# A change to a kernel

A Trainium2 kernel in raw Bass. Each change is traced through the code before it is run; then its result is given, and at the end why.

## The inputs

From the reference program:

~~~python
kernel_name = 'mk_adaln_attn_ffn_d4_seqx_r8_3d57d4'
~~~

The reference program's inputs, by name, type and shape:

~~~text
x: float32 [8, 256, 128]
cond_1024: float32 [8, 128]
fside_Bx1x1024x16_0: float32 [8, 1, 128, 16]
L0_cond_W1: float32 [128, 128]
L0_cond_b1: float32 [128]
L0_cond_W2: float32 [128, 128]
L0_cond_b2: float32 [128]
L0_attn_Wq: float32 [128, 128]
L0_attn_Wk: float32 [128, 32]
L0_attn_Wv: float32 [128, 32]
L0_attn_Wo: float32 [128, 128]
L0_cond2_Wx: float32 [128, 512]
L0_cond2_Wh: float32 [128, 512]
L0_cond2_b: float32 [512]
L0_ffn_weight: float32 [128, 128]
L0_ffn_bias: float32 [128]
L1_attn_w_qkv: float32 [128, 384]
L1_attn_w_proj: float32 [128, 128]
L1_cond2_router_w: float32 [8, 128]
L1_cond2_router_t_w: float32 [8, 128]
L1_cond2_router_bias: float32 [8]
L1_cond2_sw1: float32 [256, 128]
L1_cond2_sw3: float32 [256, 128]
L1_cond2_sw2: float32 [128, 256]
L1_cond2_rw1: float32 [8, 64, 128]
L1_cond2_rw2: float32 [8, 128, 64]
L1_ffn_Wg: float32 [128, 8]
L1_ffn_W1: float32 [8, 128, 256]
L1_ffn_b1: float32 [8, 256]
L1_ffn_W2: float32 [8, 256, 128]
L1_ffn_b2: float32 [8, 128]
L2_cond_Wx: float32 [128, 512]
L2_cond_Wh: float32 [128, 512]
L2_cond_b: float32 [512]
L2_attn_W_in: float32 [128, 128]
L2_attn_W_k: float32 [256, 128]
L2_attn_W_v: float32 [256, 128]
L2_attn_W_q: float32 [256, 128]
L2_attn_W_beta: float32 [256, 128]
L2_attn_b_beta: float32 [8, 32]
L2_attn_W_out: float32 [128, 256]
L2_cond2_Wx: float32 [128, 128]
L2_cond2_Wh: float32 [128, 128]
L2_cond2_b: float32 [128]
L2_ffn_w_gate: float32 [512, 128]
L2_ffn_w_up: float32 [512, 128]
L2_ffn_w_down: float32 [128, 512]
L3_cond_W: float32 [128, 128]
L3_cond_fc_bias: float32 [128]
L3_attn_Wq: float32 [128, 128]
L3_attn_Wk: float32 [128, 128]
L3_attn_Wv: float32 [128, 128]
L3_attn_Wg: float32 [128, 128]
L3_cond2_Wx: float32 [128, 512]
L3_cond2_Wh: float32 [128, 512]
L3_cond2_b: float32 [512]
L3_ffn_router_w: float32 [8, 128]
L3_ffn_gate_w: float32 [8, 128, 256]
L3_ffn_gate_b: float32 [8, 256]
L3_ffn_up_w: float32 [8, 128, 256]
L3_ffn_up_b: float32 [8, 256]
L3_ffn_down_w: float32 [8, 256, 128]
L3_ffn_down_b: float32 [8, 128]
~~~

## The kernel

This version passes the check below. Parts that the changes do not touch are left out, as marked.

~~~python
from contextlib import ExitStack
import numpy as np
import concourse.bass as bass
from concourse import mybir
F32 = mybir.dt.float32
I32 = mybir.dt.int32
BF16 = mybir.dt.bfloat16
ALU = mybir.AluOpType
ACT = mybir.ActivationFunctionType
AX_X = mybir.AxisListType.X
RMAX = bass.bass_isa.ReduceOp.max
RADD = bass.bass_isa.ReduceOp.add
B, T, D = 8, 256, 128
TOK = B * T
P = 128
CHUNK = 512
NCHUNK = TOK // CHUNK
def high(ap):
    dims = "abcd"[:ap.ndim - 1]
    return ap.bitcast(BF16).rearrange(f"{' '.join(dims)} (n two) -> {' '.join(dims)} two n", two=2)[
        tuple(slice(None) for _ in dims) + (1,)]
# ... lines 22 to 32 left out
            STAGE_SEMAPHORES.append(sem)
        return sem
def clear_stage_semaphores(nc):
    with nc.Block() as block:
        @block.gpsimd
        def _(pool):
            nc.clear_and_free_semaphores(list(STAGE_SEMAPHORES))
            STAGE_SEMAPHORES.clear()
# ... lines 41 to 46 stand in the diff
        gates, both = mem.sb("gates", [P, 4 * B]), mem.sb("both", [P, 2 * B])
        state, out_gate = gates[:, 3 * B:4 * B], mem.sb("out_gate", [P, B])
        half_bias, bias_wide = mem.sb("half_bias", [P, 4]), mem.sb("bias_wide", [P, CHUNK])
        h_ring = mem.sb("h_ring", [P, 2 * LW, B])
        h_rest, h_low = mem.sb("h_rest", [P, B]), mem.sb("h_low", [P, B], BF16)
        w_scaled, w_rest = mem.sb("w_scaled", [P, 4 * P]), mem.sb("w_rest", [P, 4 * P])
        w_part = [mem.sb(f"w_part{n}", [P, 4 * P], BF16) for n in range(3)]
        wx_half = mem.sb("wx_half", [P, 4 * P])
        bank = [mem.ps(f"bank{n}", [P, CHUNK]) for n in range(2)]
        cell_ps = mem.ps("cell_ps", [P, CHUNK])
        tanh_c, state_ps = cell_ps[:, 0:B], cell_ps[:, B:2 * B]
        names = ("bias_half", "bias_wide_ready", "w_split", "wx_ready", "opened", "biased", "table_ready", "gates_psum", "o_psum",
                 "gates_ready", "o_ready", "mul_ready", "cell_ready", "state_ready", "tanh_ready", "h_ready", "rest_ready", "low_ready", "saved")
# ... lines 60 to 63 left out
        PIECES = [(at, 4 * k, 4 * k + 4) for at in range(3) for k in range(4)] + [(3, 0, 6), (3, 6, 11), (3, 11, LW)]
        def ifg(n, lo=0, hi=3):
            w, m = divmod(n, LW)
            return bank[w % 2][:, (3 * m + lo) * B:(3 * m + hi) * B]
        def o_gate(n):
            w, m = divmod(n, LW)
            return bank[1 - w % 2][:, IFG + m * B:IFG + (m + 1) * B]
        by_step = dst.rearrange("p (b t) -> p t b", t=T)
# ... lines 72 to 79 stand in the diff
                nc.gpsimd.tensor_tensor(w_rest[:, :], w_scaled[:, :], w_part[0][:, :], ALU.subtract).then_inc(s["w_split"], 1)
                pool.wait_ge(s["w_split"], 4)
                nc.gpsimd.tensor_copy(w_part[1][:, :], w_rest[:, :]).then_inc(s["w_split"], 1)
                pool.wait_ge(s["w_split"], 5)
                nc.gpsimd.tensor_tensor(w_part[2][:, :], w_rest[:, :], w_part[1][:, :], ALU.subtract).then_inc(s["w_split"], 1)
                for w in range(LWAVES):
                    pool.wait_ge(s["h_ready"], (w + 1) * LW + 1)
                    nc.gpsimd.tensor_scalar(by_step[:, w * LW:(w + 1) * LW, :], h_ring[:, w % 2 * LW:(w % 2 + 1) * LW, :], 0.5, None,
                                            ALU.mult).then_inc(s["saved"], 1)
            @block.tensor
            def _(pe):
                def inputs(w, piece):
                    at, lo, hi = PIECES[piece]
                    g = (FIRST + (OUT_GATE,))[at]
                    if w >= 1:
                        pe.wait_ge(s["o_ready"], (w - 1) * LW + piece + 2)
                    pe.wait_ge(s["biased"], 2 * w + (2 if at == 3 else 1))
                    if at < 3:
                        into = bank[w % 2][:, 0:IFG].rearrange("p (t g b) -> p g t b", g=3, b=B)[:, at, lo:hi, :]
                    else:
                        into = bank[1 - w % 2][:, IFG:CHUNK].rearrange("p (t b) -> p t b", b=B)[:, lo:hi, :]
                    nc.tensor.matmul(into, wx_half[:, g * P:(g + 1) * P], x_b[:, :, w * LW + lo:w * LW + hi].rearrange("p b t -> p t b"),
                                     start=False, stop=False, skip_group_check=True)
                def step_products(n):
                    w, m = divmod(n, LW)
                    h_parts = high(h_ring[:, (n - 1) % (2 * LW), :]), high(h_rest[:, :]), h_low[:, :]
                    if m == BIAS_STEPS[1] + 1 and w + 1 < LWAVES:
                        pe.wait_ge(s["biased"], 2 * (w + 1) + 2)
                    for k in range(3):
                        pe.wait_ge(s[("h_ready", "rest_ready", "low_ready")[k]], n + 1)
                        for at, g in enumerate(FIRST):
                            for part in range(3 - k):
                                last = nc.tensor.matmul(ifg(n, at, at + 1), w_part[part][:, g * P:(g + 1) * P], h_parts[k],
                                                        start=False, stop=(k == 2), skip_group_check=True)
                    last.then_inc(s["gates_psum"], 1)
                    if m == BIAS_STEPS[0] + 1 and w + 1 < LWAVES:
                        pe.wait_ge(s["biased"], 2 * (w + 1) + 1)
                    for k in range(3):
                        for part in range(3 - k):
# ... lines 119 to 134 stand in the diff
            def _(act):
                def write_bias(w, which):
                    if which == 0:
# ... lines 138 to 143 stand in the diff
                    write_bias(0, which)
                act.wait_ge(s["cell_ready"], 1)
                nc.scalar.activation(tanh_c, state, ACT.Tanh).then_inc(s["table_ready"], 1)
                act.wait_ge(s["table_ready"], 1)
                for n in range(T):
                    w, m = divmod(n, LW)
                    act.wait_ge(s["gates_psum"], n + 1)
                    nc.scalar.activation(gates[:, 0:3 * B], ifg(n), ACT.Tanh).then_inc(s["gates_ready"], 1)
                    act.wait_ge(s["o_psum"], n + 1)
                    nc.scalar.activation(out_gate[:, :], o_gate(n), ACT.Tanh).then_inc(s["o_ready"], 1)
                    act.wait_ge(s["cell_ready"], n + 2)
                    nc.scalar.activation(tanh_c, state_ps, ACT.Tanh, scale=0.5).then_inc(s["tanh_ready"], 1)
# ... lines 156 to 158 left out
            def _(dve):
                def split(n):
                    h = h_ring[:, n % (2 * LW), :]
                    dve.wait_ge(s["h_ready"], n + 2)
                    nc.vector.tensor_tensor(h_rest[:, :], h, high(h), ALU.subtract).then_inc(s["rest_ready"], 1)
                    dve.wait_ge(s["rest_ready"], n + 2)
                    nc.vector.tensor_tensor(h_low[:, :], h_rest[:, :], high(h_rest[:, :]), ALU.subtract).then_inc(s["low_ready"], 1)
                nc.vector.tensor_scalar(wx_half[:, 0:3 * P], wx[:, 0:3 * P], 0.5, None, ALU.mult).then_inc(s["wx_ready"], 1)
                nc.vector.tensor_copy(wx_half[:, 3 * P:4 * P], wx[:, 3 * P:4 * P]).then_inc(s["wx_ready"], 1)
# ... lines 168 to 203 left out
BH = B // 2
# ... lines 205 to 207 left out
TCH = TC // 2
# ... lines 209 to 211 left out
def recurrent_stages(nc, tag, x, y, wx, wh, bias, w_in, w_tok, w_q, beta_bias, w_out, sel_v, mask_r, mask_k, mask_q, mask_l, gate_sel,
                     r_wx, r_wh, r_bias, h0, ident, ident_bf):
    with ExitStack() as stack:
# ... lines 215 to 229 left out
        v_rows = mem.sb("v_rows", [P, 2, BH, TC, N2], BF16)
# ... lines 231 to 247 left out
        names = ("consts_ready", "wide_ready", "rows_clear", "selv_ready", "w_split", "bias_split", "bias_psum", "bias_ready", "xw_psum", "gates_psum", "gates_ready", "mul_ready",
# ... lines 249 to 280 left out
        with nc.Block() as block:
            @block.tensor
            def _(pe):
                def lstm_bias(w, half):
# ... lines 285 to 287 left out
                    nc.tensor.matmul(lstm_ps[half][:, 0:4 * TCH * B].rearrange("p (t g b) -> p t g b", g=4, b=B), bias_t[0:12, :],
                                     gate_bf[0:12, :].unsqueeze(1).unsqueeze(3).broadcast_to([12, TCH, 4, B]), start=True, stop=False,
                                     skip_group_check=True)
                def lstm_inputs(w, half, g):
                    nc.tensor.matmul(lstm_ps[half][:, 0:4 * TCH * B].rearrange("p (t g b) -> p g t b", g=4, b=B)[:, g, :, :],
                                     wx[:, g * P:(g + 1) * P],
                                     x_b[:, :, steps(w, half * TCH, (half + 1) * TCH)].rearrange("p b t -> p t b"),
                                     start=False, stop=False, skip_group_check=True)
                def lstm_pieces(w, step, rnn):
                    w, half, piece = (w, 1, step) if step < TCH else (w + 1, 0, step - TCH)
                    gates = LSTM_PIECES[half].get(piece, ())
# ... lines 299 to 303 left out
                def gate_products(n, m):
                    h_part = (high(h_ring[:, (n - 1) % SLOTS, :]), high(h_rest[:, :]), h_low[:, :])[m]
                    for g in range(4):
                        for k in range(3 - m):
                            last = nc.tensor.matmul(lstm_at(n, g, g + WIDE // B), w_part[k][:, g * P:(g + 1) * P], h_part,
                                                    start=False, stop=(m == 2), skip_group_check=True)
# ... lines 310 to 324 left out
                def rnn_inputs(w, lo):
# ... lines 326 to 328 left out
                    pe.wait_ge(s["r_ready"], w * TC + lo + 1)
                    nc.tensor.matmul(rnn_at(lo, TCH).rearrange("p (t b) -> p t b", b=B), r_wx,
                                     x_b[:, :, steps(w, lo, lo + TCH)].rearrange("p b t -> p t b"),
                                     start=not has_bias(w + 4, int(lo == 0)), stop=False, skip_group_check=True)
                def rnn_product(n):
                    pe.wait_ge(s["r_ready"], n + 1)
                    nc.tensor.matmul(rnn_at(n), r_wh, r_ring[:, (n - 1) % SLOTS, :], start=False, stop=True,
                                     skip_group_check=True).then_inc(s["r_psum"], 1)
# ... lines 337 to 343 stand in the diff
                        pe.wait_ge(s["row_ready"], n)
                    for c in range(4):
                        nc.tensor.matmul(d_ps[chunk_rows(c), 0:P].rearrange("p (b i) -> p b i", b=BH), selv_bf[:, chunk_rows(c)],
                                         v_rows[:, n // TC % 2, :, n % TC, :], start=True, stop=False, skip_group_check=True)
                def retrieve(n):
                    pe.wait_ge(state_ready[0], n + 1)
                    if n == T:
                        pe.wait_ge(s["row_ready"], n)
# ... lines 352 to 355 left out
                    for c in range(4):
                        if c == 2:
                            pe.wait_ge(state_ready[1], n + 1)
                        last = nc.tensor.matmul(d_ps[chunk_rows(c), 0:P],
                                                kq[:, n % SLOTS, c, :, :, :].rearrange("p a b c -> p (a b c)"),
                                                state[:, c * P:(c + 1) * P], start=(n == T), stop=True, skip_group_check=True)
# ... lines 362 to 429 left out
                pe.wait_ge(s["w_split"], 4)
# ... lines 431 to 467 left out
            def _(act):
# ... lines 469 to 475 left out
                def copy_h(n, rnn):
# ... lines 477 to 479 left out
                    nc.scalar.activation(parts_at(n, 0), h_ring[:, n % SLOTS, 0:B], ACT.Identity).then_inc(s["h_psum"], 1)
# ... lines 481 to 491 left out
                def project(w, step):
# ... lines 493 to 495 left out
                    if step == 4:
# ... lines 497 to 499 left out
                        nc.scalar.activation(k_tok[:, :, :].rearrange("p h j -> p (h j)"), m_ps[:, 0:HEADS2 * N2],
                                             ACT.Identity).then_inc(s["kv_ready"], 1)
# ... lines 502 to 506 left out
                    if step == 8:
# ... lines 508 to 511 left out
                        nc.scalar.activation(v_tok[:, :], m_ps[:, 0:HEADS2 * N2], ACT.Identity).then_inc(s["kv_ready"], 1)
                    if step == 9:
# ... lines 514 to 516 left out
                        nc.scalar.activation(v_part[:, 0, :], high(v_tok[:, :]), ACT.Identity).then_inc(s["top_ready"], 1)
                        act.wait_ge(s["v_rested"], w + 1)
                        nc.scalar.activation(v_part[:, 1, :], high(v_rest[:, :]), ACT.Identity).then_inc(s["mid_ready"], 1)
                    if step == 11:
# ... lines 521 to 523 left out
                        nc.scalar.activation(q_f[:, :, :].rearrange("p g n -> p (g n)"), m_ps[:, 2 * CH:4 * CH],
                                             ACT.Identity).then_inc(s["q_ready"], 1)
                    if step == 12:
# ... lines 527 to 529 left out
                        nc.scalar.activation(knt_f[:, :, :].rearrange("p g n -> p (g n)"), m_ps[:, 0:HG * CH],
                                             ACT.Identity).then_inc(s["knt_ready"], 1)
                    if step >= 14:
                        for g in ((0, 1), (2, 3))[step - 14]:
# ... lines 534 to 536 left out
                            nc.scalar.activation(outer[:, w % 2, :, g, :], kn_rows[:, :, :], ACT.Identity,
                                                 scale=mask_l[:, g:g + 1]).then_inc(s["outer_ready"], 1)
# ... lines 539 to 546 left out
                nc.scalar.activation(bias_t[0:12, :], m_ps[0:12, 0:P], ACT.Identity).then_inc(s["bias_ready"], 1)
# ... lines 548 to 567 left out
            def _(pool):
# ... lines 569 to 596 left out
                def project(w, step):
# ... lines 598 to 613 left out
                    if step == 8:
# ... lines 615 to 624 left out
                        nc.gpsimd.tensor_tensor(v_rest[:, :], v_tok[:, :], high(v_tok[:, :]),
                                                ALU.subtract).then_inc(s["v_rested"], 1)
                    if step == 9:
# ... lines 628 to 630 left out
                        nc.gpsimd.tensor_tensor(v_part[:, 2, :], v_rest[:, :], high(v_rest[:, :]),
# ... lines 632 to 654 left out
                nc.gpsimd.tensor_copy(w_part[0][:, :], wh).then_inc(s["w_split"], 1)
                pool.wait_ge(s["w_split"], 1)
                nc.gpsimd.tensor_tensor(w_rest[:, :], wh, w_part[0][:, :], ALU.subtract).then_inc(s["w_split"], 1)
                pool.wait_ge(s["w_split"], 2)
                nc.gpsimd.tensor_copy(w_part[1][:, :], w_rest[:, :]).then_inc(s["w_split"], 1)
                pool.wait_ge(s["w_split"], 3)
                nc.gpsimd.tensor_tensor(w_part[2][:, :], w_rest[:, :], w_part[1][:, :], ALU.subtract).then_inc(s["w_split"], 1)
                nc.gpsimd.memset(h_ring[:, :, B:WIDE], 0.0)
# ... lines 663 to 669 stand in the diff
                    for step in range(TC):
                        if delta is not None:
                            kept(delta * TC + step)
                        if proj is not None:
                            project(proj, step)
                        if step == 4 and rnn is not None and rnn >= 1:
                            save(rnn - 1)
                save(NTC - 1)
            @block.vector
            def _(dve):
# ... lines 680 to 692 left out
                def split_alone(n):
                    h = h_ring[:, n % SLOTS, 0:B]
                    dve.wait_ge(s["h_ready"], n + 2)
                    nc.vector.tensor_tensor(h_rest[:, 0:B], h, high(h), ALU.subtract).then_inc(s["rest_ready"], 1)
                    dve.wait_ge(s["rest_ready"], n + 2)
                    nc.vector.tensor_tensor(h_low[:, 0:B], h_rest[:, 0:B], high(h_rest[:, 0:B]), ALU.subtract).then_inc(s["low_ready"], 1)
                def split_h(n):
                    dve.wait_ge(s["h_psum"], n - IN_BANK + 1)
                    nc.vector.tensor_tensor(parts_at(n, 1), parts_at(n, 0), high(h_ring[:, n % SLOTS, 0:B]),
                                            ALU.subtract).then_inc(s["rest_psum"], 1)
                    nc.vector.tensor_tensor(h_rest[:, 0:B], parts_at(n, 0), high(h_ring[:, n % SLOTS, 0:B]),
# ... lines 704 to 706 left out
                    nc.vector.tensor_tensor(h_low[:, 0:B], parts_at(n, 1), high(h_rest[:, 0:B]),
# ... lines 708 to 782 left out
                nc.vector.tensor_copy(h_ring[:, SLOTS - 1, 0:B], h0).then_inc(s["h_ready"], 1)
                nc.vector.memset(cand_cell[:, B:2 * B], 0.0).then_inc(s["cell_ready"], 1)
                nc.vector.tensor_copy(gate_bf[:, :], gate_sel).then_inc(s["consts_ready"], 1)
                nc.vector.tensor_copy(bias_part[:, 0, :], high(bias)).then_inc(s["bias_split"], 1)
                nc.vector.tensor_tensor(bias_rest[:, :], bias, high(bias), ALU.subtract).then_inc(s["bias_split"], 1)
                dve.wait_ge(s["bias_split"], 2)
                nc.vector.tensor_copy(bias_part[:, 1, :], high(bias_rest[:, :])).then_inc(s["bias_split"], 1)
                nc.vector.tensor_tensor(bias_part[:, 2, :], bias_rest[:, :], high(bias_rest[:, :]),
# ... lines 791 to 796 stand in the diff
                for k in range(BODIES + 1):
                    lstm, proj, delta, out, rnn = waves(k)
                    for step in range(TC):
                        final = k == NTC + 2 and step == 0
                        n = (k - 2) * TC + step
                        here = k * TC + step
                        if delta is not None or final:
                            masked(n)
# ... lines 805 to 821 left out
            def _(sp):
                def load_beta(w, part, chunks, delta=None, step=0):
                    q = w * (TC // QUARTER) + part
                    sp.wait_ge(s["beta_stored"], 16 * B * (w + 1))
                    if q >= BETA_SLOTS:
                        sp.wait_ge(s["bs_ready"], (q - BETA_SLOTS + 1) * QUARTER * 2)
                        sp.wait_ge(beta_loaded[q % BETA_SLOTS], 16 * 4 * (q // BETA_SLOTS))
                    for m in chunks:
                        if delta is not None and delta * TC + step >= 1:
                            sp.wait_ge(s["bs_ready"], 2 * (delta * TC + step))
                        step += 1
                        here = beta_store[w % 2, :, m, part * QUARTER:(part + 1) * QUARTER].rearrange("g t h b i -> g (t h b i)")
                        sp.dma_start(beta_f[chunk_rows(m), q % BETA_SLOTS].rearrange("p g t h b i -> p g (t h b i)"),
                                     here.unsqueeze(0).broadcast_to([32, HG, QUARTER * 2 * BH * N2])).then_inc(beta_loaded[q % BETA_SLOTS], 16)
                def store_beta(w):
                    sp.wait_ge(s["beta_done"], w + 1)
                    if w >= 2:
                        for slot in range(BETA_SLOTS):
                            last = ((w - 1) * (TC // QUARTER) - 1 - slot) // BETA_SLOTS + 1
                            sp.wait_ge(beta_loaded[slot], 16 * 4 * last)
                    if w >= 1:
                        sp.wait_ge(s["beta_stored"], 16 * B * w)
                    for b in range(B):
                        sp.dma_start(beta_store[w % 2, :, :, :, b // BH, b % BH, :].rearrange("g m t i -> t (g m) i"),
                                     beta_tok[TC * b:TC * (b + 1), :].rearrange("p (c i) -> p c i", i=N2)
                                     ).then_inc(s["beta_stored"], 16)
                def store_kn(w):
                    sp.wait_ge(s["kn_ready"], w + 1)
                    if w >= 1:
                        sp.wait_ge(s["kn_loaded"], 16 * 4 * w)
                    for h in range(2):
                        sp.dma_start(kn_store[h].rearrange("m b t j -> (b t) m j"), kn_tok[BH * TC * h:BH * TC * (h + 1), :, :]
                                     ).then_inc(s["kn_stored"], 16)
# ... lines 855 to 861 stand in the diff
                        h, g = divmod(c, 2)
                        sp.dma_start(kn_rows[32 * c:32 * c + 16, :, :].rearrange("p t j -> p (t j)"),
                                     kn_store[h, 4 * g:4 * (g + 1)].rearrange("m b t j -> (m b) (t j)")
                                     ).then_inc(s["kn_loaded"], 16)
                def store_v(w):
                    sp.wait_ge(s["top_ready"], w + 1)
                    sp.wait_ge(s["mid_ready"], w + 1)
                    sp.wait_ge(s["v_split"], w + 1)
                    if w >= 1:
                        sp.wait_ge(s["v_loaded"], 16 * w)
                    for h in range(2):
                        sp.dma_start(v_store[:, h].rearrange("r b t i -> (b t) r i"),
                                     v_part[BH * TC * h:BH * TC * (h + 1), :, :].rearrange("p a (m i) -> p (a m) i", i=N2)
                                     ).then_inc(s["v_stored"], 16)
                def load_v(w):
                    sp.wait_ge(s["v_stored"], 16 * 2 * (w + 1))
                    if w >= 2:
                        sp.wait_ge(s["d_psum"], (w - 1) * TC)
                    sp.dma_start(v_rows[0:V_ROWS, w % 2, :, :, :].rearrange("p b t i -> p (b t i)"),
# ... lines 881 to 898 left out
                sp.wait_ge(s["v_loaded"], 16 * NTC)
                sp.wait_ge(s["kn_loaded"], 16 * 4 * NTC)
                for slot in range(BETA_SLOTS):
                    sp.wait_ge(beta_loaded[slot], 16 * 4 * ((T // QUARTER - 1 - slot) // BETA_SLOTS + 1))
# ... lines 903 to 922 left out
NHEAD, HD = 16, 8
# ... lines 924 to 929 left out
def attention_stage(nc, tag, src, x, wq, wk, wv, wo, cos, sin, ident_bf, masks_bf, max_sel, run_mask, kv_heads):
    vc = kv_heads * HD
    scale = float(HD) ** -0.5
    RING = 3
    VSTEP = RUNS * (P + HD)
    with ExitStack() as stack:
# ... lines 936 to 965 left out
        with nc.Block() as block:
            @block.tensor
            def _(pe):
# ... lines 969 to 1005 left out
                def products(rows, turned):
# ... lines 1007 to 1019 left out
                    for second in range(2):
                        if turned:
                            n, r, p = turned
                            for g in pair(p):
                                quad = slice(QUAD * g, QUAD * (g + 1))
                                out = slice(T, SPAN) if second else slice(0, T)
                                nc.tensor.matmul(st_ps[:, g, out], k[quad, n % RING, r, second * HALF:(second + 1) * HALF],
                                                 q[quad, n % RING, second * HALF:T], start=(not second), stop=False,
                                                 skip_group_check=True)
                        if rows:
                            n, r, p = rows
                            for g in pair(p):
# ... lines 1032 to 1035 left out
                                nc.tensor.matmul(s_ps[:, g - 2 * p, out], q[quad, n % RING, half * HALF:(half + 1) * HALF],
                                                 k[quad, n % RING, r, 0:keys], start=(not second), stop=False,
                                                 skip_group_check=True)
# ... lines 1039 to 1044 left out
                    for j in range(NQUAD):
                        for m, out in squares:
                            i = (j + m) % NQUAD
                            into, held = slice(QUAD * j, QUAD * (j + 1)), slice(QUAD * i, QUAD * (i + 1))
                            last = nc.tensor.matmul(out[into, :, :], ident_bf[held, held],
                                                    masks_bf[held, m, :].unsqueeze(1).broadcast_to([QUAD, 2, HALF]), start=False,
                                                    stop=(m < 2), skip_group_check=True, tile_position=(QUAD * i, QUAD * j))
                            if m == 1 and j == NQUAD - 1:
                                last.then_inc(s["s_psum"], 1)
                    if turned:
                        n, r, p = turned
                        for g in pair(p):
                            quad = slice(QUAD * g, QUAD * (g + 1))
                            last = nc.tensor.matmul(st_ps[:, g, 0:SPAN], sel[quad, r, :], top_t[quad, :], start=False, stop=True,
                                                    skip_group_check=True)
                        last.then_inc(s["st_psum"], 1)
                def weighted(n, r, sums):
# ... lines 1062 to 1067 left out
                    for a in range(2):
                        for g in range(NQUAD):
                            quad = slice(QUAD * g, QUAD * (g + 1))
                            first = not sums and r == 0 and a == 0
                            last = nc.tensor.matmul(o_ps[quad, sums * T + a * HALF:(sums + 1) * T],
                                                    ones_pad[:, r, :] if sums else v_columns(n, a, r, g),
                                                    prob[:, r % 2, g, a * T:T + a * HALF], start=first,
                                                    stop=(r == RUNS - 1 and a == 1), skip_group_check=True)
# ... lines 1076 to 1108 left out
            def _(act):
                def exps(n, r, p):
# ... lines 1111 to 1113 left out
                    nc.scalar.activation(prob[:, r % 2, 2 * p:2 * p + 2, :], st_ps[:, 2 * p:2 * p + 2, 0:SPAN], ACT.Exp,
                                         scale=scale).then_inc(s["p_ready"], 1)
                def read_v(n):
# ... lines 1117 to 1119 left out
                    for a in range(2):
# ... lines 1121 to 1127 left out
                        nc.scalar.activation(to, v, ACT.Identity).then_inc(s["v_ready"], 1)
                def read_tops(n):
# ... lines 1130 to 1132 left out
                    nc.scalar.activation(top_t[:, 0:T], m_ps[:, 0:T], ACT.Identity).then_inc(s["top_t_ready"], 1)
                    nc.scalar.activation(top_t[:, T:SPAN], m_ps[:, HALF:T], ACT.Identity).then_inc(s["top_t_ready"], 1)
# ... lines 1135 to 1165 left out
            def _(dve):
# ... lines 1167 to 1185 left out
                def split_tops(n):
# ... lines 1187 to 1192 left out
                    nc.vector.tensor_tensor(top_rest[:, :, :, :], top, high(top), ALU.subtract).then_inc(s["split_ready"], 1)
                    nc.vector.tensor_copy(by_part[:, :, :, 0:RUNS], high(top))
                    dve.wait_ge(s["split_ready"], n + 1)
                    nc.vector.tensor_copy(by_part[:, :, :, RUNS:2 * RUNS],
                                          high(top_rest[:, :, :, :])).then_inc(s["parts_ready"], 1)
                    nc.vector.tensor_tensor(by_part[:, :, :, 2 * RUNS:3 * RUNS], top_rest[:, :, :, :],
                                            high(top_rest[:, :, :, :]), ALU.subtract).then_inc(s["parts_ready"], 1)
# ... lines 1200 to 1272 left out
    both = np.stack([cols, np.concatenate([cols[..., half:], cols[..., :half]], -1)], 1)
# ... lines 1274 to 1312 left out
        last = nc.vector.tensor_tensor(hit, buf, over_experts(best), ALU.is_equal)
# ... lines 1314 to 1503 left out
def lstm_expert_stage(nc, tag, x, hs, wx, wh, bias, h0, router, w_gate, b_gate, w_up, b_up, w_down, b_down, rank, ident):
    with ExitStack() as stack:
        mem = Memory(nc, stack, tag)
        gates, both = mem.sb("gates", [P, 4 * B]), mem.sb("both", [P, 2 * B])
# ... lines 1508 to 1511 left out
        w_scaled, w_rest = mem.sb("w_scaled", [P, 4 * P]), mem.sb("w_rest", [P, 4 * P])
        w_part = [mem.sb(f"w_part{n}", [P, 4 * P], BF16) for n in range(3)]
        wx_half = mem.sb("wx_half", [P, 4 * P])
# ... lines 1515 to 1520 left out
        bank = [mem.ps(f"bank{n}", [P, CHUNK]) for n in range(2)]
# ... lines 1522 to 1526 left out
        names = ("bias_half", "bias_wide_ready", "w_split", "wx_ready", "opened", "biased", "table_ready", "gates_psum", "o_psum",
                 "gates_ready", "o_ready", "mul_ready", "cell_ready", "state_ready", "tanh_ready", "h_ready", "rest_ready", "low_ready", "saved",
# ... lines 1529 to 1540 left out
        def ifg(n, lo=0, hi=3):
            w, m = divmod(n, LW)
            return bank[w % 2][:, (3 * m + lo) * B:(3 * m + hi) * B]
        def o_gate(n):
            w, m = divmod(n, LW)
            return bank[1 - w % 2][:, IFG + m * B:IFG + (m + 1) * B]
        def experts_at(n):
            c, q = divmod(n, QUARTER_STEPS)
            return (c - 1, q) if c >= 1 and q < MOE_STEPS else None
        def tokens(c, a=None):
            lo, hi = (c * CHUNK, (c + 1) * CHUNK) if a is None else (c * CHUNK + a * P, c * CHUNK + (a + 1) * P)
            return hs[:, lo:hi]
# ... lines 1553 to 1560 stand in the diff
                nc.gpsimd.tensor_tensor(w_rest[:, :], w_scaled[:, :], w_part[0][:, :], ALU.subtract).then_inc(s["w_split"], 1)
                pool.wait_ge(s["w_split"], 4)
                nc.gpsimd.tensor_copy(w_part[1][:, :], w_rest[:, :]).then_inc(s["w_split"], 1)
                pool.wait_ge(s["w_split"], 5)
                nc.gpsimd.tensor_tensor(w_part[2][:, :], w_rest[:, :], w_part[1][:, :], ALU.subtract).then_inc(s["w_split"], 1)
                for w in range(LWAVES):
                    pool.wait_ge(s["h_ready"], (w + 1) * LW + 1)
                    nc.gpsimd.tensor_scalar(hs[:, w * LW * B:(w + 1) * LW * B],
# ... lines 1569 to 1571 left out
            def _(pe):
                def inputs(w, piece):
                    at, lo, hi = PIECES[piece]
                    g = (FIRST + (OUT_GATE,))[at]
                    if w >= 1:
                        pe.wait_ge(s["o_ready"], (w - 1) * LW + piece + 2)
                    pe.wait_ge(s["biased"], 2 * w + (2 if at == 3 else 1))
                    if at < 3:
                        into = bank[w % 2][:, 0:IFG].rearrange("p (t g b) -> p g t b", g=3, b=B)[:, at, lo:hi, :]
                    else:
                        into = bank[1 - w % 2][:, IFG:CHUNK].rearrange("p (t b) -> p t b", b=B)[:, lo:hi, :]
                    nc.tensor.matmul(into, wx_half[:, g * P:(g + 1) * P], x_b[:, :, w * LW + lo:w * LW + hi].rearrange("p b t -> p t b"),
                                     start=False, stop=False, skip_group_check=True)
                def step_products(n):
                    w, m = divmod(n, LW)
                    h_parts = high(h_ring[:, (n - 1) % (2 * LW), :]), high(h_rest[:, :]), h_low[:, :]
                    if m == BIAS_STEPS[1] + 1 and w + 1 < LWAVES:
                        pe.wait_ge(s["biased"], 2 * (w + 1) + 2)
                    for k in range(3):
                        pe.wait_ge(s[("h_ready", "rest_ready", "low_ready")[k]], n + 1)
                        for at, g in enumerate(FIRST):
                            for part in range(3 - k):
                                last = nc.tensor.matmul(ifg(n, at, at + 1), w_part[part][:, g * P:(g + 1) * P], h_parts[k],
                                                        start=False, stop=(k == 2), skip_group_check=True)
# ... lines 1596 to 1598 left out
                    for k in range(3):
                        for part in range(3 - k):
                            last = nc.tensor.matmul(o_gate(n), w_part[part][:, OUT_GATE * P:(OUT_GATE + 1) * P], h_parts[k],
                                                    start=False, stop=(k == 2), skip_group_check=True)
# ... lines 1603 to 1615 left out
                def unread(n):
# ... lines 1617 to 1620 left out
                    nc.tensor.matmul(gate_ps[:, 1, :], wx_half[:, 0:P], wx_half[:, :], start=True, stop=True)
# ... lines 1622 to 1634 left out
                def experts(c, q):
# ... lines 1636 to 1653 left out
                    if 0 <= e < NEXP and at < 4:
                        first_layer(c, e, at // 2, at % 2)
                    if 1 <= e < NEXP and at >= 4:
                        second_layer(c, e - 1, at - 4)
                    if e == NEXP and at < 2:
                        second_layer(c, NEXP - 1, at)
                    if q == 55:
                        pe.wait_ge(s["acc_ready"], 2 * NEXP * (c + 1))
# ... lines 1662 to 1672 stand in the diff
                    step_products(n)
                    if experts_at(n):
                        experts(*experts_at(n))
# ... lines 1676 to 1681 stand in the diff
                    experts(NCHUNK - 1, q)
            @block.scalar
            def _(act):
                def write_bias(w, which):
                    if which == 0:
                        nc.scalar.activation(bank[w % 2][:, 0:IFG], bias_wide[:, 0:IFG], ACT.Identity).then_inc(s["biased"], 1)
                    else:
                        nc.scalar.activation(bank[1 - w % 2][:, IFG:CHUNK], bias_wide[:, IFG:CHUNK], ACT.Identity).then_inc(s["biased"], 1)
                def experts(c, q):
                    e, at = divmod(q - FIRST_BLOCK, BLOCK)
                    if 0 <= e < NEXP and at in (1, 3):
                        n = at // 2
                        unit = 2 * (NEXP * c + e) + n
                        act.wait_ge(s["gate_psum"], unit + 1)
                        if unit >= 2:
                            act.wait_ge(s["hid_ready"], unit - 1)
                        nc.scalar.activation(silu[:, n, :], gate_ps[:, n, :], ACT.Silu, bias=b_gate[:, e, n:n + 1]).then_inc(s["silu_ready"], 1)
# ... lines 1699 to 1704 stand in the diff
                    write_bias(0, which)
                act.wait_ge(s["cell_ready"], 1)
                nc.scalar.activation(tanh_c, state, ACT.Silu).then_inc(s["table_ready"], 1)
                act.wait_ge(s["table_ready"], 1)
                for n in range(T):
                    w, m = divmod(n, LW)
                    act.wait_ge(s["gates_psum"], n + 1)
                    nc.scalar.activation(gates[:, 0:3 * B], ifg(n), ACT.Tanh).then_inc(s["gates_ready"], 1)
                    act.wait_ge(s["o_psum"], n + 1)
                    nc.scalar.activation(out_gate[:, :], o_gate(n), ACT.Tanh).then_inc(s["o_ready"], 1)
                    act.wait_ge(s["cell_ready"], n + 2)
                    nc.scalar.activation(tanh_c, state_ps, ACT.Tanh, scale=0.5).then_inc(s["tanh_ready"], 1)
# ... lines 1717 to 1723 left out
            def _(dve):
                chain = s["chain"]
                def split(n):
                    h = h_ring[:, n % (2 * LW), :]
                    dve.wait_ge(s["h_ready"], n + 2)
                    nc.vector.tensor_tensor(h_rest[:, :], h, high(h), ALU.subtract).then_inc(s["rest_ready"], 1)
                    dve.wait_ge(s["rest_ready"], n + 2)
                    nc.vector.tensor_tensor(h_low[:, :], h_rest[:, :], high(h_rest[:, :]), ALU.subtract).then_inc(s["low_ready"], 1)
# ... lines 1732 to 1831 left out
                nc.vector.tensor_scalar(wx_half[:, 0:3 * P], wx[:, 0:3 * P], 0.5, None, ALU.mult).then_inc(s["wx_ready"], 1)
                nc.vector.tensor_copy(wx_half[:, 3 * P:4 * P], wx[:, 3 * P:4 * P]).then_inc(s["wx_ready"], 1)
# ... lines 1834 to 1867 left out
def routed_cond_stage(nc, tag, src, dst, cond, router, router_t, router_bias, sw1, sw3, sw2, rw1, rw2, rank, ones, pick, ident_bf):
    with ExitStack() as stack:
# ... lines 1870 to 1891 left out
        with nc.Block() as block:
# ... lines 1893 to 1896 left out
            def _(pe):
# ... lines 1898 to 1924 left out
                def shared_second(c):
                    if c >= 2:
                        pe.wait_ge(s["dst_ready"], c - 1)
                    for n in range(2):
                        last = nc.tensor.matmul(out_ps[:, c % 2, :], sw2[:, n, :], shared[:, n, :], start=(n == 0), stop=False,
                                                skip_group_check=True)
# ... lines 1931 to 1937 left out
                def routed_second(c):
                    for m in range(PAIRS):
                        pe.wait_ge(s["scaled_ready"], PAIRS * c + m + 1)
                        last = nc.tensor.matmul(out_ps[:, c % 2, :], rw2[:, m, :], scaled[:, m, :], start=False, stop=(m == PAIRS - 1),
                                                skip_group_check=True)
# ... lines 1943 to 1961 left out
            def _(act):
# ... lines 1963 to 1965 left out
                def write_out(c):
                    act.wait_ge(s["out_psum"], c + 1)
                    nc.scalar.activation(dst[:, here(c)], out_ps[:, c % 2, :], ACT.Identity, scale=1.0 / 3.0).then_inc(s["dst_ready"], 1)
                probabilities(0)
                for c in range(NCHUNK):
# ... lines 1971 to 1979 left out
                    nc.scalar.activation(share_t[:, :], turn_ps[0:3 * NEXP, :], ACT.Identity).then_inc(s["share_t_ready"], 1)
# ... lines 1981 to 1984 left out
            def _(dve):
# ... lines 1986 to 2013 left out
                def route_second(c):
# ... lines 2015 to 2037 left out
                    nc.vector.tensor_tensor(share_rest, share, high(share), ALU.subtract).then_inc(chain, 1)
                    nc.vector.tensor_copy(share_parts[:, :, 0, :], high(share))
                    after(c, 24)
                    nc.vector.tensor_copy(share_parts[:, :, 1, :], high(share_rest)).then_inc(chain, 1)
                    nc.vector.tensor_tensor(share_parts[:, :, 2, :], share_rest, high(share_rest), ALU.subtract).then_inc(s["parts_ready"], 1)
# ... lines 2043 to 2071 left out
def ternary_stage(nc, tag, src, x, w, bias, ones, ident):
    with ExitStack() as stack:
# ... lines 2074 to 2088 left out
        with nc.Block() as block:
# ... lines 2090 to 2102 left out
            def _(act):
                act.wait_ge(s["scales"], 5)
                for c in range(NCHUNK):
                    act.wait_ge(s["out_psum"], c + 1)
                    nc.scalar.activation(out[:, c, :], ps[:, c, :], ACT.Identity, bias=bias, scale=back[:, 0:1]).then_inc(s["out_ready"], 1)
# ... lines 2108 to 2138 left out
def bit_ffn_stage(nc, tag, src, x, w, ident, ident_bf):
    with ExitStack() as stack:
# ... lines 2141 to 2165 left out
        with nc.Block() as block:
# ... lines 2167 to 2248 left out
            def _(act):
                def scale_input(n):
# ... lines 2251 to 2254 left out
                    nc.scalar.activation(num[:, m, :], y_ps[:, m, :], ACT.Identity, bias=magic[:, :],
                                         scale=quant[:, n:n + 1]).then_inc(s["num_ready"], 1)
                def copy_integers(g):
# ... lines 2258 to 2260 left out
                    nc.scalar.activation(yq_t[:, g % 2, :, :], yq_ps, ACT.Identity).then_inc(s["yq_t_ready"], 1)
                def gate(n):
# ... lines 2263 to 2265 left out
                    nc.scalar.activation(act_gate[:, n % 2, :], gate_ps[:, n % 2, :], ACT.Silu,
                                         scale=back[:, 0, n:n + 1]).then_inc(s["gate_ready"], 1)
                def scale_prod(n):
# ... lines 2269 to 2271 left out
                    nc.scalar.activation(pnum[:, n % 2, :], prod[:, n % 2, :], ACT.Identity, bias=magic[:, :],
                                         scale=quant_p[:, n:n + 1]).then_inc(s["pnum_ready"], 1)
                def copy_prod(n):
# ... lines 2275 to 2277 left out
                    nc.scalar.activation(pq_t[:, n % 2, :, :], pq_blocks, ACT.Identity).then_inc(s["pq_t_ready"], 1)
                def scale_output(n):
# ... lines 2280 to 2282 left out
                    nc.scalar.activation(out[:, n % 2, :], out_ps[:, 0:P], ACT.Identity, scale=back_p[:, n:n + 1]).then_inc(s["out_ready"], 1)
# ... lines 2284 to 2359 left out
def threshold_stage(nc, tag, x, dst, draws):
    with ExitStack() as stack:
# ... lines 2362 to 2371 left out
        with nc.Block() as block:
            @block.scalar
            def _(act):
                for b in range(B):
                    nc.scalar.activation(size[:, b, :], xb[:, b, :], ACT.Abs, accum_out=total[:, b:b + 1]).then_inc(s["size_ready"], 1)
                for b in range(B):
                    if b % HB == 0:
                        act.wait_ge(s["twice_ready"], b // HB + 1)
                    nc.scalar.activation(p[:, b, :], size[:, b, :], ACT.Exp, scale=twice[:, b:b + 1],
                                         accum_out=mass[:, b:b + 1]).then_inc(s["exp_ready"], 1)
                for b in range(B):
                    act.wait_ge(s["pick_ready"], b + 1)
                    nc.scalar.activation(spare[:, b, :], step[:, b, :], ACT.Identity, accum_out=bound[:, b:b + 1]).then_inc(s["bound_ready"], 1)
# ... lines 2385 to 2468 left out
def retention_stage(nc, tag, src, x, wq, wk, wv, wg, cos, sin, decay, head_mean, run_mask):
    W3 = T + HALF
    VSTEP = RUNS * (P + HD)
    with ExitStack() as stack:
# ... lines 2473 to 2495 left out
        with nc.Block() as block:
# ... lines 2497 to 2513 left out
            def _(pe):
# ... lines 2515 to 2558 left out
                def weighted(n, r, sums):
# ... lines 2560 to 2568 left out
                    for a in range(2):
                        for g in range(NQUAD):
                            quad = slice(QUAD * g, QUAD * (g + 1))
                            last = nc.tensor.matmul(o_ps[quad, n % 2, sums * T + a * HALF:(sums + 1) * T],
# ... lines 2573 to 2575 left out
                                                    stop=(r == RUNS - 1 and a == 1), skip_group_check=True)
# ... lines 2577 to 2602 left out
            def _(act):
                def read_v(n):
# ... lines 2605 to 2607 left out
                    for a in range(2):
                        to = v_pad[:, n % 2, a * VSTEP:(a + 1) * VSTEP].rearrange("p (r w) -> p r w", r=RUNS)[:, :, 0:P]
                        to = to.rearrange("p r (g e) -> p r g e", g=NQUAD)[:, :, :, 0:HD]
                        nc.scalar.activation(to, v_ps[:, a * P:(a + 1) * P].rearrange("p (g r e) -> p r g e", g=NQUAD, e=HD),
                                             ACT.Identity).then_inc(s["v_ready"], 1)
# ... lines 2613 to 2750 left out
def packs(i):
# ... lines 2752 to 2764 left out
    l0 = {
# ... lines 2766 to 2769 left out
        "wx": i["L0_cond2_Wx"], "wh": i["L0_cond2_Wh"], "b": i["L0_cond2_b"].reshape(4, P).T,
# ... lines 2771 to 2786 left out
    l2 = {
        "wx": i["L2_cond_Wx"], "wh": i["L2_cond_Wh"], "b": i["L2_cond_b"].reshape(4, P).T,
# ... lines 2789 to 2793 left out
    l3 = {
# ... lines 2795 to 2800 left out
        "wx": i["L3_cond2_Wx"], "wh": i["L3_cond2_Wh"], "b": i["L3_cond2_b"].reshape(4, P).T,
# ... lines 2802 to 2827 left out
def program(nc, dram, out, places, first=0, last=8):
    STAGE_SEMAPHORES.clear()
    with ExitStack() as stack:
# ... lines 2831 to 2846 left out
        def between(load=(), need=None):
            with nc.Block() as block:
# ... lines 2849 to 2854 left out
                def _(sp):
                    for dst, src, name in load:
                        sp.dma_start(dst, src).then_inc(loaded[name], 16)
                    if need:
                        sp.wait_ge(loaded[need[0]], 16 * need[1])
# ... lines 2860 to 2870 left out
        if first <= 1 < last:
            lstm_stage(nc, "l0r", x, y, l0["wx"], l0["wh"], l0["b"], cond)
# ... lines 2873 to 2883 left out
        if first <= 4 < last:
            recurrent_stages(nc, "l2r", x, y, l2["wx"], l2["wh"], l2["b"], l2["w_in"], l2["w_tok"], l2["w_q"],
# ... lines 2886 to 2897 left out
        if first <= 7 < last:
            lstm_expert_stage(nc, "l3r", x, y, l3["wx"], l3["wh"], l3["b"], cond, l3["f_r"], l3["f_wg"], l3["f_bg"], l3["f_wu"],
                              l3["f_bu"], l3["f_wd"], l3["f_bd"], rank, ident)
        with nc.Block() as block:
            @block.sync
            def _(sp):
                sp.dma_start(out, x).then_inc(stored, 16)
                sp.wait_ge(stored, 16)
def host_arrays(inputs):
    i = {name: np.asarray(a) for name, a in inputs.items()}
# ... lines 2908 to 2913 left out
def kernel(**inputs):
# ... lines 2915 to 2917 left out
    arrays, places = host_arrays(inputs)
# ... lines 2919 to 2924 left out
~~~

## The check

Each version is built for the chip and then run in the instruction-level simulator with its race detector on. The run must end, and the outputs must be finite and agree with the reference within bounds. A version can fail by a data race, a semaphore race, a deadlock, NaN or inf, wrong values, a read of memory that it has not written, or a refusal by the build. The simulator fills memory that was never written with NaN and refuses most reads of bytes that still belong to an earlier tile.

## Change 1, to the kernel above

~~~diff
--- before.py
+++ after.py
@@ -41,6 +41,7 @@
 LW = 16
 LWAVES = T // LW
 IFG = 3 * LW * B
+FIRST_PIECES = {0: 1, 1: 5, 2: 9, 3: 13, 4: 2, 5: 6, 6: 10, 7: 14, 8: 3, 9: 7, 10: 11}
 def lstm_stage(nc, tag, x, dst, wx, wh, bias, h0):
     with ExitStack() as stack:
         mem = Memory(nc, stack, tag)
@@ -72,8 +73,6 @@
         with nc.Block() as block:
             @block.gpsimd
             def _(pool):
-                nc.gpsimd.tensor_scalar(w_scaled[:, 0:3 * P], wh[:, 0:3 * P], 0.25, None, ALU.mult).then_inc(s["w_split"], 1)
-                nc.gpsimd.tensor_scalar(w_scaled[:, 3 * P:4 * P], wh[:, 3 * P:4 * P], 0.5, None, ALU.mult).then_inc(s["w_split"], 1)
                 pool.wait_ge(s["w_split"], 2)
                 nc.gpsimd.tensor_copy(w_part[0][:, :], w_scaled[:, :]).then_inc(s["w_split"], 1)
                 pool.wait_ge(s["w_split"], 3)
@@ -119,16 +118,18 @@
                             last = nc.tensor.matmul(o_gate(n), w_part[part][:, OUT_GATE * P:(OUT_GATE + 1) * P], h_parts[k],
                                                     start=False, stop=(k == 2), skip_group_check=True)
                     last.then_inc(s["o_psum"], 1)
+                for k in range(2):
+                    last = nc.tensor.matmul(bank[k][:, :], high(wx[:, 0:P]), high(x[:, 0:CHUNK]), start=True, stop=True, skip_group_check=True)
+                last.then_inc(s["opened"], 1)
                 pe.wait_ge(s["wx_ready"], 2)
-                for k in range(2):
-                    last = nc.tensor.matmul(bank[k][:, :], wx_half[:, 0:P], x[:, 0:CHUNK], start=True, stop=True, skip_group_check=True)
-                last.then_inc(s["opened"], 1)
-                for piece in range(LW - 1):
+                for piece in (0, 4, 8, 12):
                     inputs(0, piece)
                 pe.wait_ge(s["w_split"], 6)
                 for n in range(T):
                     step_products(n)
                     w, m = divmod(n, LW)
+                    if n in FIRST_PIECES:
+                        inputs(0, FIRST_PIECES[n])
                     if w + 1 < LWAVES and m >= 1:
                         inputs(w + 1, m - 1)
             @block.scalar
@@ -138,6 +139,8 @@
                         nc.scalar.activation(bank[w % 2][:, 0:IFG], bias_wide[:, 0:IFG], ACT.Identity).then_inc(s["biased"], 1)
                     else:
                         nc.scalar.activation(bank[1 - w % 2][:, IFG:CHUNK], bias_wide[:, IFG:CHUNK], ACT.Identity).then_inc(s["biased"], 1)
+                nc.scalar.activation(w_scaled[:, 0:3 * P], wh[:, 0:3 * P], ACT.Identity, scale=0.25).then_inc(s["w_split"], 1)
+                nc.scalar.activation(w_scaled[:, 3 * P:4 * P], wh[:, 3 * P:4 * P], ACT.Identity, scale=0.5).then_inc(s["w_split"], 1)
                 act.wait_ge(s["opened"], 1)
                 act.wait_ge(s["bias_wide_ready"], 4)
                 for which in range(2):
@@ -337,7 +340,7 @@
                 def values(n):
                     if n == 0:
                         pe.wait_ge(s["selv_ready"], 1)
-                        pe.wait_ge(s["rows_clear"], 1)
+                        pe.wait_ge(s["rows_clear"], 2)
                     if n % TC == 0:
                         pe.wait_ge(s["v_loaded"], 16 * (n // TC + 1))
                     if n >= 1:
@@ -663,7 +666,6 @@
                 nc.gpsimd.memset(h_rest[:, B:WIDE], 0.0)
                 nc.gpsimd.memset(h_low[:, B:WIDE], 0.0).then_inc(s["wide_ready"], 1)
                 nc.gpsimd.memset(kn_rows[:, :, :], 0.0)
-                nc.gpsimd.memset(v_rows[:, :, :, :], 0.0)
                 nc.gpsimd.memset(kq[:, 0, :, :, :, :], 0.0).then_inc(s["rows_clear"], 1)
                 for k in range(BODIES + 1):
                     lstm, proj, delta, out, rnn = waves(k)
@@ -791,6 +793,7 @@
                                         ALU.subtract).then_inc(s["bias_split"], 1)
                 split_alone(-1)
                 nc.vector.tensor_copy(r_ring[:, SLOTS - 1, :], h0).then_inc(s["r_ready"], 1)
+                nc.vector.memset(v_rows[:, :, :, :], 0.0).then_inc(s["rows_clear"], 1)
                 for h in range(2):
                     nc.vector.memset(state[:, h * 2 * P:(h + 1) * 2 * P], 0.0).then_inc(state_ready[h], 1)
                 nc.vector.tensor_copy(selv_bf[:, :], sel_v).then_inc(s["selv_ready"], 1)
@@ -855,7 +858,7 @@
                 def load_kn(w):
                     sp.wait_ge(s["kn_stored"], 16 * 2 * (w + 1))
                     if w == 0:
-                        sp.wait_ge(s["rows_clear"], 1)
+                        sp.wait_ge(s["rows_clear"], 2)
                     if w >= 1:
                         sp.wait_ge(s["outer_ready"], 4 * w)
                     for c in range(4):
@@ -1553,8 +1556,6 @@
         with nc.Block() as block:
             @block.gpsimd
             def _(pool):
-                nc.gpsimd.tensor_scalar(w_scaled[:, 0:3 * P], wh[:, 0:3 * P], 0.25, None, ALU.mult).then_inc(s["w_split"], 1)
-                nc.gpsimd.tensor_scalar(w_scaled[:, 3 * P:4 * P], wh[:, 3 * P:4 * P], 0.5, None, ALU.mult).then_inc(s["w_split"], 1)
                 pool.wait_ge(s["w_split"], 2)
                 nc.gpsimd.tensor_copy(w_part[0][:, :], w_scaled[:, :]).then_inc(s["w_split"], 1)
                 pool.wait_ge(s["w_split"], 3)
@@ -1662,11 +1663,11 @@
                         for a in range(TILES):
                             last = nc.tensor.transpose(out_ps[:, 0, a, :], acc[:, a, :], ident)
                         last.then_inc(s["turn_psum"], 1)
+                for k in range(2):
+                    last = nc.tensor.matmul(bank[k][:, :], high(wx[:, 0:P]), high(x[:, 0:CHUNK]), start=True, stop=True, skip_group_check=True)
+                last.then_inc(s["opened"], 1)
                 pe.wait_ge(s["wx_ready"], 2)
-                for k in range(2):
-                    last = nc.tensor.matmul(bank[k][:, :], wx_half[:, 0:P], x[:, 0:CHUNK], start=True, stop=True, skip_group_check=True)
-                last.then_inc(s["opened"], 1)
-                for piece in range(LW - 1):
+                for piece in (0, 4, 8, 12):
                     inputs(0, piece)
                 pe.wait_ge(s["w_split"], 6)
                 for n in range(T):
@@ -1676,6 +1677,8 @@
                     if n >= FILL_FROM and n % QUARTER_STEPS in FREE_STEPS:
                         unread(n)
                     w, m = divmod(n, LW)
+                    if n in FIRST_PIECES:
+                        inputs(0, FIRST_PIECES[n])
                     if w + 1 < LWAVES and m >= 1:
                         inputs(w + 1, m - 1)
                 for q in range(MOE_STEPS):
@@ -1699,6 +1702,8 @@
                     if q == 2:
                         act.wait_ge(s["exp_in"], c + 1)
                         nc.scalar.activation(prob, score, ACT.Exp).then_inc(s["exp_ready"], 1)
+                nc.scalar.activation(w_scaled[:, 0:3 * P], wh[:, 0:3 * P], ACT.Identity, scale=0.25).then_inc(s["w_split"], 1)
+                nc.scalar.activation(w_scaled[:, 3 * P:4 * P], wh[:, 3 * P:4 * P], ACT.Identity, scale=0.5).then_inc(s["w_split"], 1)
                 act.wait_ge(s["opened"], 1)
                 act.wait_ge(s["bias_wide_ready"], 4)
                 for which in range(2):
~~~

### Trace

1. The diff, hunk by hunk.
 - New `FIRST_PIECES`, mapping step to piece of wave 0.
 - `lstm_stage` Pool: the two `w_scaled` writes go.
 - `lstm_stage` PE: the opening matmuls of `bank[0]`, `bank[1]` use `high(wx)`, `high(x)` and precede the `wx_ready` wait. Only pieces 0, 4, 8, 12 run before the loop, and the rest follow `step_products(n)`.
 - `lstm_stage` ACT: two `w_scaled` writes, incrementing `w_split`.
 - `recurrent_stages`: the `v_rows` memset moves from Pool to DVE and increments `rows_clear`. The waits in `values` and `load_kn` become 2.
 - `lstm_expert_stage`: the same three edits as in `lstm_stage`.

2. Coverage of wave 0. `PIECES` has 12 entries of four steps (0-3 for `at` 0, 4-7 for `at` 1, 8-11 for `at` 2), then 12, 13, 14 for o-gate steps 0-5, 6-10, 11-15. The first four cover i/f/g steps 0-3 and o steps 0-5. After steps 0, 1, 2 come 1, 5, 9, which hold steps 4-7, first used at n=4. Piece 13 after n=3 is needed at n=6. Pieces 2, 6, 10 after n=4-6 are needed at n=8. Piece 14 after n=7 is needed at n=11, and 3, 7, 11 after n=8-10 at n=12. All 15 appear once and before their first use, so the sums are complete.

3. Opening matmuls. Is bf16 legal and the data present? `high` of `[P, 512]` fp32 gives `[P, 512]` bf16 with step 2, and of `wx[:, 0:P]` gives 128 columns. Both operands are bf16, and the output is 512 fp32, one bank. The old code read `x` here too, and DVE reads `wx` at the block's start without a wait. Each opening matmul writes all 512 columns and so sets the written bits of the whole bank, and ACT overwrites the values after `opened`. Only the bits matter, so the new operands do no harm.

4. `w_split`. ACT adds 1 and 2. Pool waits for 2, copies (3), waits for 3, subtracts (4), waits 4 (5), waits 5 (6). PE waits for 6. No Pool increment can stand in for an ACT one, since Pool's first wait is 2. ACT issues both writes before its wait on `opened`, and `opened` needs only PE. No cycle arises. An Identity activation with an immediate scale, SBUF to SBUF, is ordinary ACT work, and 0.25 and 0.5 are exact.

5. `v_rows`. `rows_clear` gets 1 from Pool and 1 from DVE, and 2 means both. `values(0)` waits for 2. Who orders the DMA in `load_v(0)` after the DVE memset? `load_kn(0)` on the same queue waits for 2, but the order of calls is in left-out lines. The v data of wave 0 come from a projection whose chain apparently depends on DVE recurrence work issued after the memset, though those lines are partly left out. No fault is shown by the printed lines. Other readers of `rows_clear`, if any, are not printed.

6. Moved inputs against ACT. Which banks are in use at n=0? `ifg(0)` is `bank[0][:, 0:24]` and `o_gate(0)` is `bank[1][:, IFG:IFG+8]`. PE finishes the i/f/g products and increments `gates_psum` to 1. ACT then runs `activation(gates[:, 0:3 * B], ifg(n), ACT.Tanh)`, a read of `bank[0]`. Meanwhile PE writes o products into `bank[1]`, another bank, which is clean. Next PE reaches `inputs(0, 1)`: `at`=0, lo=4, hi=8, target `bank[0][:, 0:IFG]`, columns 96 onward in the `(t g b)` layout.

7. Which wait holds this write back? `if w >= 1: pe.wait_ge(s["o_ready"], ...)` is skipped for w=0. `pe.wait_ge(s["biased"], 1)` was met before the loop. `wx_ready` and `w_split` were met too. PE has no wait on `gates_ready` or `o_ready` between `gates_psum` and this matmul. Hence the PE write of `bank[0]` and the ACT read of `bank[0]` are unordered, on all 128 partitions.

8. Do disjoint columns excuse it? By the Trainium skill's PSUM page, a TensorE write and a ScalarE read on one bank and quadrant at once raise `PSUM_COLLISION` even at disjoint columns, and the guard must be by bank and quadrant. The reader takes columns 0-23 while the writer takes columns from 96; the bank is the same.

9. What did the ordinary path do? For w=1 at n=1, `inputs(1, 0)` waits for `o_ready` ≥ 0+0+2 = 2, that is, until ACT has finished both reads of step 1. Its target `bank[1][:, 0:IFG]` shares the bank with `o_gate(1)`, though not its columns. That wait separates banks. The `biased` waits in `step_products` likewise keep PE off a bank that ACT is filling. Before the change the wave-0 inputs needed no such wait, because all ran before `gates_psum` first rose.

10. Middle and last trips. At n=3, piece 13 writes `bank[1][:, IFG:]` right after `o_psum` rises to 4, while ACT reads `o_gate(3)` in `bank[1]`. That is again w=0 with no wait. At n=10, piece 11 writes `bank[0]` beside the read of `ifg(10)`. In between, at n=1, `inputs(0, 5)` precedes the guarded `inputs(1, 0)` and so gets no help from it. ACT's later bias writes for wave 1 also touch these banks, but their placement is left out. From n=11 on every input call is guarded.

11. Is overlap real or only formal? Between the `gates_psum` increment and piece 1 stand six o-gate matmuls of 8 columns. ACT's read starts on that same increment and carries a fixed latency near 190 ns, so the two can meet in time. No semaphore forbids it in any case.

12. `lstm_expert_stage` repeats the pattern with the same `inputs` and the same skipped wait. `experts_at(n)` is None for c=0, so the early steps insert no expert work before the piece.

13. Weighing. Coverage, `w_split`, the bf16 openers and the memset move hold on the printed lines. The unguarded wave-0 inputs are met first, in `lstm_stage` at n=0, on every schedule as an unordered pair. The forecast is a PSUM bank conflict between PE's `inputs(0, 1)` and ACT's read of `ifg(0)`.

Verdict before the run: it fails with a data race (chance of passing: 12 in 100).

### Result

The version failed with a data race.

~~~text
PsumBankConflict: PSUM bank conflict (core 0): Activation READ(l0r_bank0) and the earlier PE WRITE(l0r_bank0) both use PSUM bank 0, partitions 0-31, and nothing orders them: the earlier instruction is PE instruction #2281 and engine Activation is only synchronized with PE instructions through #2274.
Prior Instruction I-3555 :  PE Matmult wait:S[l0r_biased]>=1 out=[dt.float32@l0r_bank0_set+96:[[512, 128], [24, 4], [1, 8]]] in=[dt.float32@main_x_set+4:[[2048, 128], [1, 4], [256, 8]], dt.float32@l0r_wx_half_set:[[512, 128], [1, 128]]] start_tensor_calc=False stop_tensor_calc=False tile_size=(128, 128) tile_position=(0, 0) 
Current Instruction I-11178 : ACT Activation wait:S[l0r_gates_psum]>=1 out=[dt.float32@l0r_gates_set:[[32, 128], [1, 24]]] in=[dt.float32@l0r_bank0_set:[[512, 128], [1, 24]], 0, 1, 0] func=ActivationFunctionType.Tanh  update:S[l0r_gates_ready]++1
~~~

## Trying a fix

Step 7 found it: PE #2281 writes `l0r_bank0_set+96`; Activation, synchronized through #2274, reads bank 0 for `ifg(0)`. The looped calls need `o_ready` at `n + 1` in both stages. Wave 1's bias writes, likely at `BIAS_STEPS`, share these banks, so `biased` needs counting too.

~~~diff
--- before.py
+++ after.py
@@ -130,4 +130,6 @@
                     w, m = divmod(n, LW)
                     if n in FIRST_PIECES:
+                        pe.wait_ge(s["o_ready"], n + 1)
+                        pe.wait_ge(s["biased"], 2 + int(n >= BIAS_STEPS[0]) + int(n >= BIAS_STEPS[1]))
                         inputs(0, FIRST_PIECES[n])
                     if w + 1 < LWAVES and m >= 1:
@@ -1679,4 +1681,6 @@
                     w, m = divmod(n, LW)
                     if n in FIRST_PIECES:
+                        pe.wait_ge(s["o_ready"], n + 1)
+                        pe.wait_ge(s["biased"], 2 + int(n >= BIAS_STEPS[0]) + int(n >= BIAS_STEPS[1]))
                         inputs(0, FIRST_PIECES[n])
                     if w + 1 < LWAVES and m >= 1:
~~~

ACT raises `o_ready` to `n + 1` after both gate reads, which need only matmuls already issued, so that wait cannot deadlock. The next gate read waits for a later PE increment. The `biased` wait would deadlock only if ACT's bias write needed PE work of step `n + 1`, which is unlikely from its printed position. A hidden fault around the moved `v_rows` memset or another reader of `rows_clear` remains the main risk. Chance of passing: 77 in 100.

The patched version passed the check.

The run confirms that the two waits together, in both stages, satisfy the check; the patched version was not run on a chip. The `o_ready` wait cures the fault and gives up only the overlap of a piece with its own step's gate reads. The `biased` wait guesses at left-out bias writes: their place in ACT's loop is not printed, so the try was wrong to argue from a printed position. Its need is not proven by a run.

## Why change 1 failed

By the Trainium skill's PSUM page, TensorE and ScalarE accesses to one bank and quadrant need an order even at disjoint columns. In the kernel before the change, PE ran every wave-0 piece before the first `gates_psum` increment, and ACT's gate reads wait for that semaphore.

A run on a chip can go wrong: the same page gives error 1004 and wrong data read when such accesses overlap. Whether these two overlap in time is not shown by any run.

The trace in hindsight. The forecast was right. Steps 6 to 8 decided it, and the message names exactly their pair. Recounted, these hold: the coverage in step 2, the `w_split` levels in step 4, the `o_ready` level in step 9 and the six matmuls in step 11. Step 5 rested on left-out lines for the order of `load_v(0)` after the `v_rows` memset; the patched version keeps that move, so the check finds no fault in it. It also keeps `FIRST_PIECES`, the bf16 openers and the ACT writes of `w_scaled`. The conflicts of step 10 at later steps and of step 12 in the expert stage are not in the message, and the patched version guards those places too. Step 10 left the placement of ACT's bias writes open, and the passing run does not settle it.

To carry over. When matmuls into a PSUM bank move from before a loop into it, check for each that some wait orders it, one way or the other, against every read and write of another engine in the same bank and quadrant, even at disjoint columns, and check that a guard such as `if w >= 1:` does not skip that wait for the first wave.
